# A change to a kernel

A Trainium2 kernel in raw Bass. Each change is traced through the code before it is run; then its result is given, and at the end why.

## The inputs

From the reference program:

~~~python
kernel_name = 'mk_dlrm_tower_d1_rec_r8_9b7a50'
~~~

The reference program's inputs, by name, type and shape:

~~~text
r_bottom_mlp_out: float32 [2048, 128]
ids: int32 [2048, 27]
tbl_0: float32 [1250, 128]
tbl_1: float32 [1250, 128]
tbl_2: float32 [125000, 128]
tbl_3: float32 [1250, 128]
tbl_4: float32 [1000, 128]
tbl_5: float32 [1250, 128]
tbl_6: float32 [12500, 128]
tbl_7: float32 [1000, 128]
tbl_8: float32 [1250, 128]
tbl_9: float32 [1000, 128]
tbl_10: float32 [1250, 128]
tbl_11: float32 [1000, 128]
tbl_12: float32 [1000, 128]
tbl_13: float32 [1250, 128]
tbl_14: float32 [1250, 128]
tbl_15: float32 [1000, 128]
tbl_16: float32 [1250, 128]
tbl_17: float32 [12500, 128]
tbl_18: float32 [12500, 128]
tbl_19: float32 [12500, 128]
tbl_20: float32 [1000, 128]
tbl_21: float32 [1250, 128]
tbl_22: float32 [12500, 128]
tbl_23: float32 [1250, 128]
tbl_24: float32 [1000, 128]
tbl_25: float32 [12500, 128]
tbl_26: float32 [12500, 128]
W_top1: float32 [607, 512]
b_top1: float32 [512]
W_top2: float32 [512, 256]
b_top2: float32 [256]
W_top3: float32 [256, 1]
~~~

## The kernel

This version passes the check below. Parts that the changes do not touch are left out, as marked.

~~~python
from contextlib import ExitStack
import concourse.bass as bass
from concourse import mybir
F32 = mybir.dt.float32
F32R = mybir.dt.float32r
I32 = mybir.dt.int32
U32 = mybir.dt.uint32
ALU = mybir.AluOpType
ACT = mybir.ActivationFunctionType
P = 128
QUADS = 4
QS = P // QUADS
HALF = 2 * P
BANK = 512
BANKS = 5
SELECTED = 10
SPAN = 8
RING = 5
TILE_SLOTS = 2
ID_SLOTS = 10
STAGE_OF = [0, 1, 2, 3, 0, 1, 2, 3, 0, 1]
# ... lines 22 to 26 left out
def dlrm_tower(nc, bottom, ids, sel_ids, gather_tables, select_tables, w_top1, b_top1, w_top2, b_top2, w_top3, out):
    B, D = bottom.shape
    NGA, NSEL = len(gather_tables), len(select_tables)
    NF = NGA + NSEL
    HALVES = B // HALF
    TILES = 2 * HALVES
    PAIRS = NF * (NF - 1) // 2
    H1, H2 = w_top1.shape[1], w_top2.shape[1]
    M1, M2 = H1 // P, H2 // P
    QN = HALF // QUADS
    assert D == P and w_top1.shape[0] == D + PAIRS + D and NF < QS and M1 == 4 and M2 == 2
    NG = NF - 1
# ... lines 39 to 45 stand in the diff
        k, g = f * (f - 1) // 2, 0
        while g < f:
            n = min(f - g, P - k % P)
            PACKS.append((f, g, n, k // P, k % P))
            k, g = k + n, g + n
    PACKS.sort(key=lambda pack: -pack[3])
    PACKS_OF = [len([pack for pack in PACKS if pack[3] == c]) for c in range(CH)]
# ... lines 53 to 56 left out
    NGR = -(-NGA // 4)
    GROUPS = [list(range(g * NGA // NGR, (g + 1) * NGA // NGR)) for g in range(NGR)]
    shapes = sorted({t.shape[0] for t in select_tables})
    FOURS = []
    for rows in shapes:
# ... lines 62 to 65 left out
    CHUNKS = [table_chunks(t.shape[0])[1] for t in select_tables]
    CHUNK_AT = [sum(CHUNKS[:i]) for i in range(NSEL)]
    TWOS = [(four[a:a + 2], k, chunks) for four, k, chunks in FOURS for a in range(0, len(four), 2)]
    TWOS = TWOS[:1] + TWOS[-1:] + TWOS[1:-2] + [([i], k, chunks) for four, k, chunks in TWOS[-2:-1] for i in four]
    TABLE_ORDER = [i for two, _, _ in TWOS for i in two]
    PIECE = BANK // D
    PIECES = [(TABLE_ORDER.index(i), a, min(PIECE, CHUNKS[i] - a)) for two, _, chunks in TWOS for a in range(0, chunks, PIECE) for i in two]
    SPLIT_BY = [max(p for p, (x, _, _) in enumerate(PIECES) if x == n) + 1 for n in range(NSEL)]
    PIECES_OF = [[p for p, (n, _, _) in enumerate(PIECES) if TABLE_ORDER[n] in two] for two, _, _ in TWOS]
    PIECE_AT = {(n, a): p for p, (n, a, _) in enumerate(PIECES)}
    SETS = [TWOS] + [FOURS] * (HALVES - 1)
    ONEHOTS = [[(j, c) for j, (_, _, chunks) in enumerate(sets) for c in range(chunks)] for sets in SETS]
    OH_AT = [sum(len(one) for one in ONEHOTS[:h]) for h in range(HALVES + 1)]
    ROW_IDS = sorted({c for _, _, c in FOURS})
    ROW_AT = {c: sum(x for x in ROW_IDS if x < c) for c in ROW_IDS}
    GRAMS = P // QUADS // SPAN
    TWO = QUADS // 2
    SIDE = P // 2
    ROWS = SIDE + TWO * NF
    COLS = TWO * NG
    def rows_behind(h, j):
# ... lines 87 to 128 stand in the diff
    ids_v = ids.rearrange("(n p) f -> p n f", p=P)
    bottom_v = bottom.rearrange("(m b p) d -> m p b d", b=HALF // P, p=P)
    out_v = out.rearrange("(m s t b) one -> t m s (b one)", s=QUADS, t=2, b=QS)
    grams = nc.dram_tensor("grams", [TILES, QUADS, NF, NG, QS], F32, kind="Internal").ap()
    with ExitStack() as ctx:
        def sb(name, shape, dt=F32):
            return ctx.enter_context(nc.sbuf_tensor(name, shape, dt))
        def sem(name):
            return ctx.enter_context(nc.semaphore(name))
        ident = sb("ident", [P, P])
        row_id = sb("row_id", [P, sum(ROW_IDS)], I32)
        ids_all = sb("ids_all", [P, ID_SLOTS, NGA], I32)
        ids_bc = sb("ids_bc", [P, NSEL, HALF], I32)
        onehot = sb("onehot", [P, RING, 4 * HALF], F32R)
        tab_hi = sb("tab_hi", [P, sum(CHUNKS), D], F32R)
        tab_lo = sb("tab_lo", [P, sum(CHUNKS), D], F32R)
        emb = sb("emb", [P, TILE_SLOTS, NGA, D])
# ... lines 146 to 152 stand in the diff
        w1_hi = sb("w1_hi", [P, CH + 1, H1], F32R)
# ... lines 154 to 180 stand in the diff
        ident_ready = sem("ident_ready")
        table_staged = [sem(f"table_staged_{i}") for i in range(1 + max(STAGE_OF))]
# ... lines 183 to 196 stand in the diff
        h1_hi_ready = sem("h1_hi_ready")
        weights_loaded = sem("weights_loaded")
        gathered = [[sem(f"gathered_{t}_{g}") for g in range(NGR)] for t in range(TILE_SLOTS)]
        onehot_ready = sem("onehot_ready")
        onehot_used = sem("onehot_used")
        filled = sem("filled")
        freed = [sem(f"freed_{b}") for b in range(BANKS)]
        grammed = sem("grammed")
        extracted = sem("extracted")
        stored = sem("stored")
        packs_loaded = [sem(f"packs_loaded_{c}") for c in range(CH)]
        packs_pool = [sem(f"packs_pool_{c}") for c in range(CH)]
        packed_hi_ready = sem("packed_hi_ready")
        packed_split = sem("packed_split")
        bot_loaded = sem("bot_loaded")
        bottom_hi_ready = sem("bottom_hi_ready")
        y_stored = sem("y_stored")
        block = ctx.enter_context(nc.Block())
        def bank(*key):
            return work[:, use[key][0], :]
        def is_filled(eng, *key):
            eng.wait_ge(filled, fill[key])
        def is_freed(eng, *key):
            eng.wait_ge(freed[use[key][0]], use[key][1] + 1)
# ... lines 221 to 230 left out
        def _(sp):
            sp.dma_start(ids_all[:, 0:2, :], ids_v[:, 0:2, :]).then_inc(ids_loaded[0], 16)
            for n, i in enumerate(TABLE_ORDER):
                if i in SET_START:
                    j = SET_START.index(i)
                    two = slice(i, i + len(TWOS[j][0]))
                    sp.dma_start(ids_bc[:, two, :], sel_ids[0][:, two, :].to_broadcast([P, len(TWOS[j][0]), HALF])).then_inc(ids_bc_first[j], 16)
                ahead = [x for x in range(n) if STAGE_OF[x] == STAGE_OF[n]]
                if ahead:
                    sp.wait_ge(table_hi, ahead[-1] + 1)
                    sp.wait_ge(table_lo, SPLIT_BY[ahead[-1]])
                k, chunks = table_chunks(select_tables[i].shape[0])
                for part in (slice(0, k // 16 * 16), slice(k // 16 * 16, k)):
                    sp.dma_start(stage[STAGE_OF[n]][part, 0:chunks * D],
# ... lines 245 to 280 stand in the diff
            is_freed(sp, "y", 0)
            sp.dma_start(out_v[0], y_rows[0:HALVES, :].rearrange("m (s b) -> m s b", s=QUADS)).then_inc(y_stored, 16)
            sp.wait_ge(y_stored, 32)
        @block.gpsimd
        def _(pool):
            for c in ROW_IDS:
# ... lines 287 to 308 left out
        def _(pe):
# ... lines 310 to 314 left out
            def select(h, j):
                four, k, chunks = SETS[h][j]
                banks = [take_bank("select", h, j, b) for b in range(-(-len(four) // 2))]
                for c in range(chunks):
                    at = OH_AT[h] + ONEHOTS[h].index((j, c))
                    pe.wait_ge(onehot_ready, at + 1)
                    for i, f in enumerate(four):
                        if h == 0 and c == 0:
                            pe.wait_ge(table_hi, TABLE_ORDER.index(f) + 1)
                        if h == 0 and c % PIECE == 0:
                            pe.wait_ge(table_lo, PIECE_AT[TABLE_ORDER.index(f), c] + 1)
# ... lines 326 to 331 left out
            def rows(t, groups):
                for g in groups:
                    features = GROUPS[g]
                    pe.wait_ge(gathered[t % TILE_SLOTS][g], (t // TILE_SLOTS + 1) * 16 * len(features))
                    out = take_bank("rows", t, g)
                    for j, f in enumerate(features):
                        last = nc.tensor.transpose(out[:, j * P:(j + 1) * P], emb[:, t % TILE_SLOTS, f, :], ident[:, :])
                    last.then_inc(filled, 1)
            def products(t, us):
                for b, n in enumerate(upto["gram", t]):
                    pe.wait_ge(freed[b], n)
                for u in us:
                    n = t * GRAMS + u
                    if n >= 2:
                        pe.wait_ge(extracted, n - 1)
# ... lines 347 to 353 stand in the diff
            def bottom_rows(h):
                pe.wait_ge(bot_loaded, (h + 1) * 16)
                out = take_bank("bottom", h)
                for b in range(HALF // P):
                    last = nc.tensor.transpose(out[:, b * P:(b + 1) * P], bot[:, b, :], ident[:, :])
# ... lines 359 to 365 stand in the diff
                    k, at = X_ROWS[c], h % 2 * ODD_AT if c == CH else PAIRS_AT + c
                    if c == CH:
                        is_freed(pe, "bottom", h)
                    else:
                        pe.wait_ge(packed_split, h * CH + n)
                    for m, out in enumerate(blocks):
                        cols = slice(m * P, (m + 1) * P)
                        nc.tensor.matmul(out, w1_hi[0:k, c, cols], x_hi[0:k, at, :], start=(n == 0 and m % 2 == 0), stop=False, skip_group_check=True)
                        nc.tensor.matmul(out, w1_hi[0:k, c, cols], x_lo[0:k, at, :], start=False, stop=False, skip_group_check=True)
                        last = nc.tensor.matmul(out, w1_lo[0:k, c, cols], x_hi[0:k, at, :], start=False, stop=(n == CH), skip_group_check=True)
                        if n == CH and m % 2:
                            last.then_inc(filled, 1)
            def mlp2(h):
                if h == 0:
                    pe.wait_ge(weights_loaded, 16 * 2)
                    pe.wait_ge(w2_split, 1)
                for m in range(M2):
                    out = take_bank("mlp2", h, m)[:, 0:HALF]
                    for c in range(M1):
                        if m == 0:
                            is_freed(pe, "mlp1", h, c // 2)
                        cols, at = slice(m * P, (m + 1) * P), H1_AT[c]
                        nc.tensor.matmul(out, w2_hi[:, c, cols], x_hi[:, at, :], start=(c == 0), stop=False)
                        nc.tensor.matmul(out, w2_hi[:, c, cols], x_lo[:, at, :], start=False, stop=False)
                        last = nc.tensor.matmul(out, w2_lo[:, c, cols], x_hi[:, at, :], start=False, stop=(c == M1 - 1))
                    last.then_inc(filled, 1)
            def mlp3(h):
                out = take_bank("mlp3", h, 0)
                for c in range(M2):
                    is_freed(pe, "mlp2", h, c)
                    for t in range(HALF // P):
                        last = nc.tensor.matmul(out[:, t:t + 1], h2[:, c, t * P:(t + 1) * P], w3[:, c:c + 1],
# ... lines 398 to 416 stand in the diff
            mlp1(HALVES - 1, X_ORDER[:1])
            mlp2(HALVES - 2)
            mlp1(HALVES - 1, X_ORDER[1:])
            mlp3(HALVES - 2)
            mlp2(HALVES - 1)
            mlp3(HALVES - 1)
            out = take_bank("y", 0)
            is_freed(pe, "mlp3", HALVES - 1, 0)
            nc.tensor.transpose(out[0:TILES, 0:P], y, ident[:, :]).then_inc(filled, 1)
# ... lines 426 to 432 stand in the diff
            dve.memset(ident[:, :], 0.0).then_inc(ident_zeroed, 1)
            dve.wait_ge(row_id_ready, len(ROW_IDS))
            nc.vector.tensor_copy(row_idf[:, :], row_id[:, :]).then_inc(row_idf_ready, 1)
            dve.wait_ge(row_idf_ready, 1)
            def split_piece(p):
                n, a, count = PIECES[p]
                i = TABLE_ORDER[n]
                rows = slice(CHUNK_AT[i] + a, CHUNK_AT[i] + a + count)
                dve.wait_ge(piece_hi, p + 1)
                nc.vector.tensor_tensor(tab_lo[0:K, rows, :].rearrange("p c d -> p (c d)"), stage[STAGE_OF[n]][0:K, a * D:(a + count) * D],
                                        hi_banks[0:K, p % 2, 0:count * D], ALU.subtract).then_inc(table_lo, 1)
            def one_hot(h, n):
                j, c = ONEHOTS[h][n]
                four, k, chunks = SETS[h][j]
# ... lines 447 to 481 stand in the diff
                    at = H1_AT[2 * b]
                    dve.wait_ge(h1_hi_ready, h * (M1 // 2) + b + 1)
                    nc.vector.scalar_tensor_tensor(out=x_lo[:, at:at + 2, :].rearrange("p m n -> p (m n)"), in0=bank("mlp1", h, b), scalar=0.0,
                                                   in1=x_hi[:, at:at + 2, :].bitcast(F32).rearrange("p m n -> p (m n)"),
                                                   op0=ALU.max, op1=ALU.subtract).then_inc(freeing("mlp1", h, b), 1)
            def relu_last():
                h = HALVES - 2
                for b in range(M1 // 2):
                    at = H1_AT[2 * b]
                    is_filled(dve, "mlp1", h, b)
                    nc.vector.tensor_scalar(x_hi[:, at:at + 2, :].rearrange("p m n -> p (m n)"), bank("mlp1", h, b), 0.0, None, ALU.max).then_inc(h1_hi_ready, 1)
                split_h1(h)
            def relu2_last():
                h = HALVES - 2
                for m in range(M2):
                    is_filled(dve, "mlp2", h, m)
                    nc.vector.tensor_scalar(h2[:, m, :], bank("mlp2", h, m)[:, 0:HALF], b2[:, m:m + 1], 0.0, ALU.add, ALU.max).then_inc(freeing("mlp2", h, m), 1)
            def round_last(c):
# ... lines 500 to 503 left out
                nc.vector.tensor_copy(x_hi[0:k, PAIRS_AT + c, :], packed[0:k, c, :]).then_inc(packed_hi_ready, 1)
            def split_packed(h):
                for n, c in enumerate(X_ORDER[1:]):
                    if h + 1 == HALVES:
                        round_last(c)
                    k = X_ROWS[c]
                    dve.wait_ge(packed_hi_ready, h * CH + n + 1)
                    nc.vector.tensor_tensor(x_lo[0:k, PAIRS_AT + c, :], packed[0:k, c, :], x_hi[0:k, PAIRS_AT + c, :].bitcast(F32), ALU.subtract).then_inc(packed_split, 1)
            def split_bottom(h):
                at = h % 2 * ODD_AT
# ... lines 514 to 539 stand in the diff
            split_h1(HALVES - 1)
        @block.scalar
        def _(act):
            def round_piece(p):
                n, a, count = PIECES[p]
                act.wait_ge(table_staged[STAGE_OF[n]], 32 * STAGE_OF[:n + 1].count(STAGE_OF[n]))
                if p >= 2:
                    act.wait_ge(table_lo, p - 1)
                nc.scalar.copy(hi_banks[0:K, p % 2, 0:count * D].bitcast(F32R), stage[STAGE_OF[n]][0:K, a * D:(a + count) * D]).then_inc(piece_hi, 1)
            def round_table(n):
                i = TABLE_ORDER[n]
                rows = slice(CHUNK_AT[i], CHUNK_AT[i] + CHUNKS[i])
                nc.scalar.copy(tab_hi[0:K, rows, :].rearrange("p c d -> p (c d)"), stage[STAGE_OF[n]][0:K, 0:CHUNKS[i] * D]).then_inc(table_hi, 1)
            def round_first(j):
                for p in PIECES_OF[j][:2]:
                    round_piece(p)
                round_table(PIECES[PIECES_OF[j][0]][0])
            def round_others(j):
                if len(TWOS[j][0]) > 1:
# ... lines 559 to 578 stand in the diff
                act.wait_ge(grammed, n + 1)
                if t:
                    act.wait_ge(stored, 16 * QUADS * t)
                nc.scalar.copy(inter[0:ROWS, :, u * SPAN:(u + 1) * SPAN],
                               gram[0:ROWS, n % 2, :, 0:COLS].rearrange("f q g -> f g q")).then_inc(extracted, 1)
            def round_packed(h):
# ... lines 585 to 593 stand in the diff
                    nc.scalar.copy(x_hi[0:k, PAIRS_AT + c, :], packed[0:k, c, :]).then_inc(packed_hi_ready, 1)
            def round_bottom(h):
                is_filled(act, "bottom", h)
                if h > 1:
                    is_filled(act, "mlp1", h - 2, 1)
                nc.scalar.copy(x_hi[:, h % 2 * ODD_AT, :].rearrange("d (t s b) -> d t s b", t=2, s=QUADS), by_tile("bottom", h)).then_inc(bottom_hi_ready, 1)
            def relu1(h):
                for b in range(M1 // 2):
                    at = H1_AT[2 * b]
                    is_filled(act, "mlp1", h, b)
                    nc.scalar.activation(x_hi[:, at:at + 2, :].rearrange("p m n -> p (m n)"), bank("mlp1", h, b), ACT.Relu).then_inc(h1_hi_ready, 1)
            def relu2(h, ms=range(M2)):
                if h == 0:
                    act.wait_ge(weights_loaded, 16 * 2)
                for m in ms:
                    is_filled(act, "mlp2", h, m)
                    nc.scalar.activation(h2[:, m, :], bank("mlp2", h, m)[:, 0:HALF], ACT.Relu, bias=b2[:, m:m + 1]).then_inc(freeing("mlp2", h, m), 1)
# ... lines 611 to 650 stand in the diff
            load_packs(act, HALVES - 1, ACT_PACKS, packs_loaded)
            relu1(last)
            result(last - 1)
            relu2(last)
            result(last)
            is_filled(act, "y", 0)
            nc.scalar.copy(y_rows, bank("y", 0)[0:TILES, 0:P]).then_inc(freeing("y", 0), 1)
            is_freed(act, "y", 0)
            act.dma_start(out_v[1], y_rows[HALVES:, :].rearrange("m (s b) -> m s b", s=QUADS)).then_inc(y_stored, 16)
NF = 27
D = 128
def kernel(**inputs):
# ... lines 663 to 668 left out
    def take(name, a):
        a = _np.ascontiguousarray(a)
        arrays[f"in_{name}"] = a
        return nc.dram_tensor(f"in_{name}", a.shape, _mybir.dt.from_np(a.dtype), kind="ExternalInput").ap()
# ... lines 673 to 682 left out
    sel_ids = ids[:, selected].reshape(-1, HALF, SELECTED).transpose(0, 2, 1)
    sel_ids = _np.concatenate([sel_ids, _np.zeros_like(sel_ids[:1])])[:, None]
# ... lines 685 to 692 left out
~~~

## The check

Each version is built for the chip and then run in the instruction-level simulator with its race detector on. The run must end, and the outputs must be finite and agree with the reference within bounds. A version can fail by a data race, a semaphore race, a deadlock, NaN or inf, wrong values, a read of memory that it has not written, or a refusal by the build. The simulator fills memory that was never written with NaN and refuses most reads of bytes that still belong to an earlier tile.

## Change 1, to the kernel above

~~~diff
--- before.py
+++ after.py
@@ -39,7 +39,7 @@
     PAIR_ROWS = [min(P, PAIRS - a) for a in range(0, PAIRS, P)]
     CH = len(PAIR_ROWS)
     X_ORDER = [CH] + list(reversed(range(CH)))
-    ONES = -(-PAIR_ROWS[-1] // QS) * QS
+    ONES = PAIR_ROWS[-1]
     X_ROWS = PAIR_ROWS[:-1] + [ONES + 1, D]
     PACKS = []
     for f in range(1, NF):
@@ -87,42 +87,78 @@
         if h:
             return {len(FOURS) - 2: range(NGR - 1), len(FOURS) - 1: range(NGR - 1, NGR)}.get(j, range(0))
         return range(j - 1, NGR if j == len(TWOS) - 1 else j) if 0 < j <= NGR else range(0)
-    def bottom_behind(h):
-        return len(FOURS) - 1 if h else len(TWOS) - 1
-    assert len(TWOS) - 1 <= NGR and len(FOURS) > 1
+    assert len(TWOS) - 1 <= NGR and len(FOURS) == 3 and HALVES > 3
     SET_START = [four[0] for four, _, _ in TWOS]
     use, fill, used, upto = {}, {}, [0] * BANKS, {}
-    def take(*key):
+    def claim(*key):
         n = use["next"] = use.get("next", -1) + 1
         use[key] = (n % BANKS, used[n % BANKS])
         used[n % BANKS] += 1
-        if key[0] != "select" and key[:2] != ("mlp1", HALVES - 1):
-            fill[key] = len(fill) + 1
+    def signal(*key):
+        fill[key] = len(fill) + 1
+    def take(*key):
+        claim(*key)
+        signal(*key)
+    def take_select(h, j):
+        for b in range(-(-len(SETS[h][j][0]) // 2)):
+            claim("select", h, j, b)
+    def take_rows(t, groups=range(NGR)):
+        for g in groups:
+            take("rows", t, g)
+    def take_gram(t):
+        upto["gram", t] = list(used)
     def take_mlp(h, *layers):
         for layer in layers:
             for m in range({"mlp1": 2, "mlp2": M2, "mlp3": 1}[layer]):
                 take(layer, h, m)
-    for h in range(HALVES):
-        for j, (four, _, _) in enumerate(SETS[h]):
-            for b in range(-(-len(four) // 2)):
-                take("select", h, j, b)
-            for g in rows_behind(h, j):
-                take("rows", 2 * h, g)
-            if j == bottom_behind(h):
-                take("bottom", h)
-        upto["gram", 2 * h] = list(used)
-        if h > 1:
-            take_mlp(h - 2, "mlp2", "mlp3")
-        for g in range(NGR):
-            take("rows", 2 * h + 1, g)
-        upto["gram", 2 * h + 1] = list(used)
-        if 0 < h < HALVES - 1:
+    def claim_mlp1(h):
+        for m in range(2):
+            claim("mlp1", h, m)
+    def signal_mlp1(h):
+        for m in range(2):
+            signal("mlp1", h, m)
+    for j in range(len(SETS[0])):
+        take_select(0, j)
+        take_rows(0, rows_behind(0, j))
+    take("bottom", 0)
+    take_gram(0)
+    take_select(1, 0)
+    take_rows(1)
+    take_gram(1)
+    take_select(1, 1)
+    take_select(1, 2)
+    take_rows(2)
+    take_gram(2)
+    take_select(2, 0)
+    take_rows(3)
+    take_gram(3)
+    take("bottom", 1)
+    take_select(2, 1)
+    take_select(2, 2)
+    take_rows(4)
+    take_gram(4)
+    take_mlp(0, "mlp1", "mlp2")
+    claim_mlp1(1)
+    take_mlp(0, "mlp3")
+    signal_mlp1(1)
+    take_rows(5)
+    take("bottom", 2)
+    take_gram(5)
+    for h in range(3, HALVES):
+        for j in range(len(SETS[h])):
+            take_select(h, j)
+            take_rows(2 * h, rows_behind(h, j))
+        take("bottom", h)
+        take_gram(2 * h)
+        take_mlp(h - 2, "mlp2", "mlp3")
+        take_rows(2 * h + 1)
+        take_gram(2 * h + 1)
+        if h < HALVES - 1:
             take_mlp(h - 1, "mlp1")
     take_mlp(HALVES - 2, "mlp1")
-    take_mlp(HALVES - 1, "mlp1")
+    claim_mlp1(HALVES - 1)
     take_mlp(HALVES - 2, "mlp2")
-    for m in range(2):
-        fill["mlp1", HALVES - 1, m] = len(fill) + 1
+    signal_mlp1(HALVES - 1)
     take_mlp(HALVES - 2, "mlp3")
     take_mlp(HALVES - 1, "mlp2", "mlp3")
     take("y", 0)
@@ -146,7 +182,11 @@
         embT = sb("embT", [P, 2, P, NF])
         inter = sb("inter", [P, COLS, QS])
         misc = sb("misc", [P, (CH + 1) * HALF])
-        with nc.sbuf_tensor("raw_hi", [P, M1 + 2, HALF], F32) as raw_hi, nc.sbuf_tensor("raw_lo", [P, M1 + 2, HALF], F32) as raw_lo:
+        with (nc.sbuf_tensor("raw_hi", [P, M1 + 2, HALF], F32) as raw_hi, nc.sbuf_tensor("raw_lo", [P, M1 + 1, HALF], F32) as raw_lo,
+              nc.sbuf_tensor("embT_first", [P, 2, P, NF], F32) as embT_first):
+            pass
+        with (nc.sbuf_tensor("raw_x", [P, 2, M1 + 2, HALF], F32), nc.sbuf_tensor("raw_w1", [P, 2, CH + 1, H1], F32) as raw_w1,
+              nc.sbuf_tensor("raw_w2", [P, 2, M1, H2], F32) as raw_w2):
             pass
         x_hi = sb("x_hi", [P, M1 + 2, HALF], F32R)
         x_lo = sb("x_lo", [P, M1 + 2, HALF], F32R)
@@ -154,27 +194,30 @@
         w1_lo = sb("w1_lo", [P, CH + 1, H1], F32R)
         w2_hi = sb("w2_hi", [P, M1, H2], F32R)
         w2_lo = sb("w2_lo", [P, M1, H2], F32R)
+        h2 = sb("h2", [P, M2, HALF])
         small = sb("small", [P, 2 * M2])
         w3, b2 = small[:, 0:M2], small[:, M2:2 * M2]
-        h2 = sb("h2", [P, M2, HALF])
+        assert 2 * P * NF <= HALF + 2 * (CH + 1) * H1 + 2 * M1 * H2 + M2 * HALF
         y = row_id[:, 0:TILES].bitcast(F32)
         y_rows = misc[0:TILES, CH * HALF:CH * HALF + P]
         packed = misc[:, 0:CH * HALF].rearrange("p (c n) -> p c n", c=CH)
         bot = misc[:, CH * HALF:(CH + 1) * HALF].rearrange("p (b d) -> p b d", d=D)
         PAIRS_AT, ODD_AT, H1_AT = 2, M1 + 1, [3, 4, 1, 2]
-        stage = [misc, inter[:, :, :].rearrange("p c n -> p (c n)")] + [raw[:, 1:, :].rearrange("p c n -> p (c n)") for raw in (raw_hi, raw_lo)]
+        stage = [misc, inter[:, :, :].rearrange("p c n -> p (c n)"), raw_hi[:, 1:, :].rearrange("p c n -> p (c n)"),
+                 raw_lo[:, :, :].rearrange("p c n -> p (c n)")]
         assert max(CHUNKS) * D <= min(COLS * QS, (M1 + 1) * HALF) and D * (HALF // P) == HALF and CH == 3 and len(TABLE_ORDER) == len(STAGE_OF)
         assert all(CHUNKS[i] * D <= (CH + 1) * HALF for n, i in enumerate(TABLE_ORDER) if STAGE_OF[n] == 0)
-        w1_bot = [packed[:, 0:2, :].rearrange("p c n -> p (c n)"), h2[:, :, :].rearrange("p m n -> p (m n)")]
-        w1_raw = [stage[3][:, c * H1:(c + 1) * H1] for c in range(2)] + [w1_bot[1]]
-        w2_raw = stage[2][:, 0:M1 * H2]
+        def tile_embT(t):
+            return (embT_first if t in (2, 3) else embT)[:, t % 2, :, :]
+        def half_embT(h):
+            return embT_first if h == 1 else embT
         work = ctx.enter_context(nc.psum_tensor("work", [P, BANKS, BANK], F32))
         row_idf = ctx.enter_context(nc.psum_tensor("row_idf", [P, sum(ROW_IDS)], F32))
         gram = ctx.enter_context(nc.psum_tensor("gram", [P, 2, SPAN, SIDE], F32))
         hi_banks = gram[:, :, :, :].rearrange("p n q c -> p n (q c)")
         ids_loaded = [sem("ids_loaded_first"), sem("ids_loaded_second"), sem("ids_loaded_rest")]
         ids_bc_first = [sem(f"ids_bc_first_{j}") for j in range(len(TWOS))]
-        ids_bc_loaded = sem("ids_bc_loaded")
+        ids_bc_loaded = [sem(f"ids_bc_loaded_{j}") for j in range(len(FOURS))]
         row_id_ready = sem("row_id_ready")
         row_idf_ready = sem("row_idf_ready")
         ident_zeroed = sem("ident_zeroed")
@@ -183,14 +226,11 @@
         table_hi = sem("table_hi")
         table_lo = sem("table_lo")
         piece_hi = sem("piece_hi")
-        w1_bot_loaded = sem("w1_bot_loaded")
-        w1_loaded = [sem(f"w1_loaded_{c}") for c in range(CH)]
+        w1_loaded = [sem(f"w1_loaded_{c}") for c in range(CH + 1)]
         w2_loaded = sem("w2_loaded")
         w1_bot_summed = sem("w1_bot_summed")
         w1_hi_ready = sem("w1_hi_ready")
         w1_split = sem("w1_split")
-        w1_padded = sem("w1_padded")
-        ones_zeroed = sem("ones_zeroed")
         ones_ready = sem("ones_ready")
         w2_hi_ready = sem("w2_hi_ready")
         w2_split = sem("w2_split")
@@ -245,36 +285,54 @@
                                  select_tables[i].rearrange("(p c) d -> p (c d)", c=chunks)[part, :]).then_inc(table_staged[STAGE_OF[n]], 16)
                 if n == 3:
                     sp.dma_start(ids_all[:, 2:, :], ids_v[:, 2:ID_SLOTS, :]).then_inc(ids_loaded[1], 16)
-            raw_last = max(n for n, to in enumerate(STAGE_OF) if to > 1)
-            sp.wait_ge(table_hi, raw_last + 1)
-            sp.wait_ge(table_lo, SPLIT_BY[raw_last])
-            for c in range(2):
-                sp.dma_start(w1_raw[c], w_top1[D + c * P:D + (c + 1) * P, :]).then_inc(w1_loaded[c], 16)
-            sp.dma_start(w2_raw.rearrange("p (c n) -> p c n", n=H2), w_top2.rearrange("(c p) n -> p c n", p=P)).then_inc(w2_loaded, 16)
-            sp.wait_ge(table_hi, NSEL)
-            sp.wait_ge(table_lo, len(PIECES))
-            sp.dma_start(bot[:, :, :], bottom_v[0]).then_inc(bot_loaded, 16)
-            sp.wait_ge(w1_padded, 1)
-            sp.dma_start(w1_raw[2][0:PAIR_ROWS[2], :], w_top1[D + 2 * P:D + PAIRS, :]).then_inc(w1_loaded[2], 16)
-            sp.dma_start(w1_raw[2][ONES:ONES + 1, :], b_top1.rearrange("(o n) -> o n", o=1)).then_inc(w1_loaded[2], 16)
+            def load_ids(h, j):
+                four = FOURS[j][0]
+                some = slice(four[0], four[-1] + 1)
+                sp.dma_start(ids_bc[:, some, :], sel_ids[h][:, some, :].to_broadcast([P, len(four), HALF])).then_inc(ids_bc_loaded[j], 16)
+            def load_weights():
+                for c in X_ORDER:
+                    if c == CH:
+                        sp.dma_start(raw_w1[:, 1, CH, :], w_top1[0:D, :]).then_inc(w1_loaded[CH], 16)
+                        sp.dma_start(raw_w1[:, 0, CH, :], w_top1[D + PAIRS:, :]).then_inc(w1_loaded[CH], 16)
+                    else:
+                        sp.dma_start(raw_w1[0:PAIR_ROWS[c], 1, c, :], w_top1[D + c * P:D + c * P + PAIR_ROWS[c], :]).then_inc(w1_loaded[c], 16)
+                    if c == CH - 1:
+                        sp.dma_start(raw_w1[ONES:ONES + 1, 1, c, :], b_top1.rearrange("(o n) -> o n", o=1)).then_inc(w1_loaded[c], 16)
+                sp.dma_start(raw_w2[:, 1, :, :], w_top2.rearrange("(c p) n -> p c n", p=P)).then_inc(w2_loaded, 16)
             def store(t):
                 sp.wait_ge(extracted, (t + 1) * GRAMS)
                 for q in range(QUADS):
                     row, col = q // TWO * SIDE + q % TWO * NF, q % TWO * NG
                     sp.dma_start(grams[t, q, 1:NF, :, :], inter[row + 1:row + NF, col:col + NG, :]).then_inc(stored, 16)
                 sp.wait_ge(stored, 16 * QUADS * (t + 1))
+            for j, (four, _, _) in enumerate(FOURS):
+                sp.wait_ge(onehot_ready, max(n for n, (two, _) in enumerate(ONEHOTS[0]) if SETS[0][two][0][0] in four) + 1)
+                load_ids(1, j)
+            sp.wait_ge(table_hi, NSEL)
+            sp.wait_ge(table_lo, len(PIECES))
+            sp.dma_start(bot[:, :, :], bottom_v[0]).then_inc(bot_loaded, 16)
             for h in range(HALVES):
-                if h + 1 < HALVES:
-                    sp.wait_ge(onehot_ready, OH_AT[h + 1])
-                    sp.dma_start(ids_bc[:, :, :], sel_ids[h + 1].to_broadcast([P, NSEL, HALF])).then_inc(ids_bc_loaded, 16)
                 store(2 * h)
+                if 1 < h < HALVES - 1:
+                    for j in range(len(FOURS)):
+                        sp.wait_ge(onehot_ready, OH_AT[h] + max(n for n, one in enumerate(ONEHOTS[h]) if one[0] == j) + 1)
+                        load_ids(h + 1, j)
                 if 2 * h + 2 == TILES - ID_SLOTS:
                     is_filled(sp, "rows", 2 * h + 1, NGR - 1)
                     sp.dma_start(ids_all[:, 0:2 * h + 2, :], ids_v[:, ID_SLOTS:, :]).then_inc(ids_loaded[2], 16)
-                if h + 1 < HALVES:
+                if h != 1 and h + 1 < HALVES:
                     is_filled(sp, "bottom", h)
                     sp.dma_start(bot[:, :, :], bottom_v[h + 1]).then_inc(bot_loaded, 16)
                 store(2 * h + 1)
+                if h == 0:
+                    for j in range(len(FOURS)):
+                        sp.wait_ge(onehot_ready, OH_AT[1] + max(n for n, one in enumerate(ONEHOTS[1]) if one[0] == j) + 1)
+                        load_ids(2, j)
+                    sp.wait_ge(ones_ready, 1)
+                elif h == 1:
+                    load_weights()
+                    is_filled(sp, "bottom", 1)
+                    sp.dma_start(bot[:, :, :], bottom_v[2]).then_inc(bot_loaded, 16)
                 if h:
                     sp.wait_ge(packed_split, CH * h)
                 load_packs(sp, h, PACKS if h + 1 < HALVES else SP_PACKS, packs_loaded)
@@ -347,7 +405,7 @@
                     for q in range(SPAN):
                         a = (u * SPAN + q) * QUADS
                         for side in range(2):
-                            two = embT[:, t % 2, a + side * TWO:a + (side + 1) * TWO, :]
+                            two = tile_embT(t)[:, a + side * TWO:a + (side + 1) * TWO, :]
                             last = nc.tensor.matmul(gram[side * SIDE:side * SIDE + TWO * NF, n % 2, q, 0:COLS], two.rearrange("d s f -> d (s f)"),
                                                     two[:, :, 0:NG], start=True, stop=True)
                     last.then_inc(grammed, 1)
@@ -359,7 +417,7 @@
                 last.then_inc(filled, 1)
             def mlp1(h, chunks=X_ORDER):
                 if h == 0:
-                    pe.wait_ge(w1_split, 3)
+                    pe.wait_ge(w1_split, CH + 1)
                 blocks = [(take_bank if X_ORDER[0] in chunks else bank)("mlp1", h, m // 2)[:, m % 2 * HALF:(m % 2 + 1) * HALF] for m in range(M1)]
                 for c in chunks:
                     n = X_ORDER.index(c)
@@ -398,19 +456,45 @@
                                                 start=(c == 0 and t == 0), stop=(c == M2 - 1), skip_group_check=True)
                 last.then_inc(filled, 1)
             pe.wait_ge(ident_ready, 1)
-            for h in range(HALVES):
-                for j in range(len(SETS[h])):
+            for j in range(len(TWOS)):
+                select(0, j)
+                rows(0, rows_behind(0, j))
+            bottom_rows(0)
+            select(1, 0)
+            products(0, range(GRAMS))
+            rows(1, range(NGR))
+            select(1, 1)
+            products(1, range(GRAMS))
+            select(1, 2)
+            rows(2, range(NGR))
+            products(2, range(GRAMS))
+            select(2, 0)
+            rows(3, range(NGR))
+            products(3, range(GRAMS))
+            bottom_rows(1)
+            select(2, 1)
+            select(2, 2)
+            rows(4, range(NGR))
+            products(4, range(GRAMS // 2))
+            mlp1(0)
+            products(4, range(GRAMS // 2, GRAMS))
+            mlp2(0)
+            mlp1(1, X_ORDER[:1])
+            mlp3(0)
+            mlp1(1, X_ORDER[1:])
+            rows(5, range(NGR))
+            bottom_rows(2)
+            products(5, range(GRAMS))
+            for h in range(3, HALVES):
+                for j in range(len(FOURS)):
                     select(h, j)
                     rows(2 * h, rows_behind(h, j))
-                    if j == bottom_behind(h):
-                        bottom_rows(h)
-                if h > 1:
-                    mlp2(h - 2)
+                bottom_rows(h)
+                mlp2(h - 2)
                 products(2 * h, range(GRAMS))
-                if h > 1:
-                    mlp3(h - 2)
+                mlp3(h - 2)
                 rows(2 * h + 1, range(NGR))
-                if 0 < h < HALVES - 1:
+                if h < HALVES - 1:
                     mlp1(h - 1)
                 products(2 * h + 1, range(GRAMS))
             mlp1(HALVES - 2)
@@ -426,7 +510,7 @@
         def rows_out(eng, copy, t, g):
             f, k = GROUPS[g][0], len(GROUPS[g])
             is_filled(eng, "rows", t, g)
-            copy(embT[:, t % 2, :, f:f + k],
+            copy(tile_embT(t)[:, :, f:f + k],
                  bank("rows", t, g)[:, 0:k * P].rearrange("d (f n) -> d n f", n=P)).then_inc(freeing("rows", t, g), 1)
         @block.vector
         def _(dve):
@@ -447,35 +531,24 @@
                 at = OH_AT[h] + n
                 if h == 0 and c == 0:
                     dve.wait_ge(ids_bc_first[j], 16)
-                elif n == 0:
-                    dve.wait_ge(ids_bc_loaded, 16 * h)
+                elif h and c == 0:
+                    dve.wait_ge(ids_bc_loaded[j], 16 * h)
                 if at >= RING:
                     dve.wait_ge(onehot_used, at - RING + 1)
                 width = len(four) * HALF
                 nc.vector.tensor_tensor(onehot[0:k, at % RING, 0:width],
                                         ids_bc[0:k, four[0]:four[-1] + 1, :].rearrange("p i n -> p (i n)"),
                                         row_idf[0:k, ROW_AT[chunks] + c:ROW_AT[chunks] + c + 1].to_broadcast([k, width]), ALU.is_equal).then_inc(onehot_ready, 1)
-            def split_w1_bottom():
-                dve.wait_ge(w1_bot_loaded, 32)
-                nc.vector.tensor_tensor(w1_bot[0], w1_bot[0], w1_bot[1], ALU.add).then_inc(w1_bot_summed, 1)
-                dve.wait_ge(w1_bot_summed, 1)
-                dve.memset(w1_bot[1][ONES - QS:ONES + 1, :], 0.0).then_inc(w1_padded, 1)
-                dve.memset(packed[ONES - QS:ONES, CH - 1, :], 0.0).then_inc(ones_zeroed, 1)
-                dve.memset(packed[ONES:ONES + 1, CH - 1, :], 1.0).then_inc(ones_ready, 1)
-                nc.vector.tensor_copy(w1_hi[:, CH, :], w1_bot[0]).then_inc(w1_hi_ready, 1)
-                dve.wait_ge(w1_hi_ready, 1)
-                nc.vector.tensor_tensor(w1_lo[:, CH, :], w1_bot[0], w1_hi[:, CH, :].bitcast(F32), ALU.subtract).then_inc(w1_split, 1)
             def split_w1(c):
                 k = X_ROWS[c]
-                dve.wait_ge(w1_loaded[c], 32 if c == 2 else 16)
-                nc.vector.tensor_copy(w1_hi[0:k, c, :], w1_raw[c][0:k, :]).then_inc(w1_hi_ready, 1)
-                dve.wait_ge(w1_hi_ready, c + 2)
-                nc.vector.tensor_tensor(w1_lo[0:k, c, :], w1_raw[c][0:k, :], w1_hi[0:k, c, :].bitcast(F32), ALU.subtract).then_inc(w1_split, 1)
+                if c == CH:
+                    dve.wait_ge(w1_loaded[c], 32)
+                    nc.vector.tensor_tensor(raw_w1[:, 1, c, :], raw_w1[:, 1, c, :], raw_w1[:, 0, c, :], ALU.add).then_inc(w1_bot_summed, 1)
+                dve.wait_ge(w1_hi_ready, X_ORDER.index(c) + 1)
+                nc.vector.tensor_tensor(w1_lo[0:k, c, :], raw_w1[0:k, 1, c, :], w1_hi[0:k, c, :].bitcast(F32), ALU.subtract).then_inc(w1_split, 1)
             def split_w2():
-                dve.wait_ge(w2_loaded, 16)
-                nc.vector.tensor_copy(w2_hi[:, :, :].rearrange("p c n -> p (c n)"), w2_raw).then_inc(w2_hi_ready, 1)
                 dve.wait_ge(w2_hi_ready, 1)
-                nc.vector.tensor_tensor(w2_lo[:, :, :].rearrange("p c n -> p (c n)"), w2_raw,
+                nc.vector.tensor_tensor(w2_lo[:, :, :].rearrange("p c n -> p (c n)"), raw_w2[:, 1, :, :].rearrange("p c n -> p (c n)"),
                                         w2_hi[:, :, :].bitcast(F32).rearrange("p c n -> p (c n)"), ALU.subtract).then_inc(w2_split, 1)
             def split_h1(h):
                 for b in range(M1 // 2):
@@ -514,26 +587,42 @@
                 dve.wait_ge(bottom_hi_ready, h + 1)
                 nc.vector.tensor_tensor(x_lo[:, at, :].rearrange("d (t s b) -> d t s b", t=2, s=QUADS), by_tile("bottom", h),
                                         x_hi[:, at, :].bitcast(F32).rearrange("d (t s b) -> d t s b", t=2, s=QUADS), ALU.subtract).then_inc(freeing("bottom", h), 1)
-            for h in range(HALVES):
-                for n, (j, c) in enumerate(ONEHOTS[h]):
-                    if h > 1 and n == RING:
+            for n, (j, c) in enumerate(ONEHOTS[0]):
+                one_hot(0, n)
+                if c % PIECE == PIECE - 1 or c == SETS[0][j][2] - 1:
+                    for i in SETS[0][j][0]:
+                        split_piece(PIECE_AT[TABLE_ORDER.index(i), c // PIECE * PIECE])
+            for n in range(len(ONEHOTS[1])):
+                one_hot(1, n)
+                if n == RING:
+                    split_bottom(0)
+                    dve.wait_ge(table_hi, NSEL)
+                    dve.memset(packed[ONES // QS * QS:ONES + 1, CH - 1, :], 1.0).then_inc(ones_ready, 1)
+            for n, (j, c) in enumerate(ONEHOTS[2]):
+                if (j, c) == (1, 0):
+                    split_packed(0)
+                    for g in range(1, NGR, 2):
+                        rows_out(dve, nc.vector.tensor_copy, 3, g)
+                one_hot(2, n)
+            split_bottom(1)
+            for c in X_ORDER:
+                split_w1(c)
+            split_w2()
+            split_h1(0)
+            split_packed(1)
+            split_h1(1)
+            for g in range(1, NGR, 2):
+                rows_out(dve, nc.vector.tensor_copy, 5, g)
+            split_bottom(2)
+            for h in range(3, HALVES):
+                for n in range(len(ONEHOTS[h])):
+                    if h > 3 and n == RING:
                         split_h1(h - 2)
                     one_hot(h, n)
-                    if h == 0 and (c % PIECE == PIECE - 1 or c == SETS[0][j][2] - 1):
-                        for i in SETS[0][j][0]:
-                            split_piece(PIECE_AT[TABLE_ORDER.index(i), c // PIECE * PIECE])
-                if h == 0:
-                    split_w1_bottom()
                 split_bottom(h)
-                if h:
-                    split_packed(h - 1)
-                if h == 0:
-                    for c in range(CH):
-                        split_w1(c)
+                split_packed(h - 1)
                 for g in range(1, NGR, 2):
                     rows_out(dve, nc.vector.tensor_copy, 2 * h + 1, g)
-                if h == 0:
-                    split_w2()
             relu_last()
             split_packed(HALVES - 1)
             relu2_last()
@@ -559,20 +648,27 @@
                     round_table(PIECES[PIECES_OF[j][-1]][0])
                 for p in PIECES_OF[j][2:]:
                     round_piece(p)
-            def load_weights():
-                act.wait_ge(table_lo, len(PIECES))
-                act.dma_start(w1_bot[0], w_top1[0:D, :]).then_inc(w1_bot_loaded, 16)
-                act.dma_start(w1_bot[1], w_top1[D + PAIRS:, :]).then_inc(w1_bot_loaded, 16)
+            def load_small():
                 with nc.allow_non_contiguous_dma(reason="a few hundred elements"):
                     act.dma_start(w3[:, :], w_top3.rearrange("(c p) one -> p (c one)", p=P)).then_inc(weights_loaded, 16)
                     act.dma_start(b2[:, :], b_top2.rearrange("(c p) -> p c", p=P)).then_inc(weights_loaded, 16)
+            def round_w1(c):
+                k = X_ROWS[c]
+                if c == CH:
+                    act.wait_ge(w1_bot_summed, 1)
+                else:
+                    act.wait_ge(w1_loaded[c], 32 if c == CH - 1 else 16)
+                nc.scalar.copy(w1_hi[0:k, c, :], raw_w1[0:k, 1, c, :]).then_inc(w1_hi_ready, 1)
+            def round_w2():
+                act.wait_ge(w2_loaded, 16)
+                nc.scalar.copy(w2_hi[:, :, :].rearrange("p c n -> p (c n)"), raw_w2[:, 1, :, :].rearrange("p c n -> p (c n)")).then_inc(w2_hi_ready, 1)
             def select_out(h, j):
                 four, k, chunks = SETS[h][j]
                 act.wait_ge(onehot_used, OH_AT[h] + max(x for x, one in enumerate(ONEHOTS[h]) if one[0] == j) + 1)
                 for b in range(-(-len(four) // 2)):
                     two = four[2 * b:2 * b + 2]
                     f, n = NGA + two[0], len(two)
-                    nc.scalar.copy(embT[:, :, :, f:f + n], bank("select", h, j, b)[:, 0:n * HALF].rearrange("d (f i p) -> d i p f", f=n, p=P)
+                    nc.scalar.copy(half_embT(h)[:, :, :, f:f + n], bank("select", h, j, b)[:, 0:n * HALF].rearrange("d (f i p) -> d i p f", f=n, p=P)
                                    ).then_inc(freeing("select", h, j, b), 1)
             def extract(t, u):
                 n = t * GRAMS + u
@@ -585,9 +681,7 @@
                 if h:
                     is_filled(act, "mlp2", h - 1, M2 - 1)
                 else:
-                    act.wait_ge(ones_zeroed, 1)
                     act.wait_ge(ones_ready, 1)
-                    act.wait_ge(w2_split, 1)
                 for c in X_ORDER[1:]:
                     k = X_ROWS[c]
                     act.wait_ge(packs_loaded[c], 16 * PACKS_OF[c] * (h + 1))
@@ -611,40 +705,77 @@
             def result(h):
                 is_filled(act, "mlp3", h, 0)
                 nc.scalar.copy(y.rearrange("p (t m) -> p t m", t=2)[:, :, h], bank("mlp3", h, 0)[:, 0:HALF // P]).then_inc(freeing("mlp3", h, 0), 1)
-            for h in range(HALVES):
-                if h:
-                    act.wait_ge(grammed, 2 * h * GRAMS)
-                if h == 0:
-                    round_first(0)
-                    round_others(0)
-                    round_first(1)
-                for j in range(len(SETS[h])):
-                    if h == 0 and j + 1 < len(TWOS):
-                        round_others(j + 1)
+            def rows_even(t):
+                for g in range(0, NGR, 2):
+                    rows_out(act, nc.scalar.copy, t, g)
+            def rows_all(t):
+                for g in range(NGR):
+                    rows_out(act, nc.scalar.copy, t, g)
+            def extract_all(t):
+                for u in range(GRAMS):
+                    extract(t, u)
+            round_first(0)
+            round_others(0)
+            round_first(1)
+            for j in range(len(TWOS)):
+                if j + 1 < len(TWOS):
+                    round_others(j + 1)
+                select_out(0, j)
+                if j + 2 < len(TWOS):
+                    round_first(j + 2)
+                elif j + 2 == len(TWOS):
+                    load_small()
+                for g in rows_behind(0, j):
+                    rows_out(act, nc.scalar.copy, 0, g)
+            round_bottom(0)
+            select_out(1, 0)
+            extract_all(0)
+            rows_all(1)
+            select_out(1, 1)
+            extract_all(1)
+            select_out(1, 2)
+            rows_all(2)
+            extract_all(2)
+            round_packed(0)
+            select_out(2, 0)
+            rows_even(3)
+            extract_all(3)
+            round_bottom(1)
+            select_out(2, 1)
+            select_out(2, 2)
+            for c in X_ORDER:
+                round_w1(c)
+            round_w2()
+            rows_all(4)
+            for u in range(GRAMS // 2):
+                extract(4, u)
+            relu1(0)
+            for u in range(GRAMS // 2, GRAMS):
+                extract(4, u)
+            relu2(0)
+            round_packed(1)
+            result(0)
+            relu1(1)
+            rows_even(5)
+            round_bottom(2)
+            extract_all(5)
+            for h in range(3, HALVES):
+                act.wait_ge(grammed, 2 * h * GRAMS)
+                for j in range(len(FOURS)):
                     select_out(h, j)
-                    if h == 0:
-                        if j + 2 < len(TWOS):
-                            round_first(j + 2)
-                        elif j + 2 == len(TWOS):
-                            load_weights()
                     for g in rows_behind(h, j):
                         rows_out(act, nc.scalar.copy, 2 * h, g)
-                    if j == bottom_behind(h):
-                        round_bottom(h)
-                if h:
-                    round_packed(h - 1)
+                round_bottom(h)
+                round_packed(h - 1)
                 for u in range(GRAMS):
                     extract(2 * h, u)
-                    if h > 1 and u < M2:
+                    if u < M2:
                         relu2(h - 2, [u])
-                if h > 1:
-                    result(h - 2)
-                for g in range(0, NGR, 2):
-                    rows_out(act, nc.scalar.copy, 2 * h + 1, g)
-                if 0 < h < HALVES - 1:
+                result(h - 2)
+                rows_even(2 * h + 1)
+                if h < HALVES - 1:
                     relu1(h - 1)
-                for u in range(GRAMS):
-                    extract(2 * h + 1, u)
+                extract_all(2 * h + 1)
             last = HALVES - 1
             act.wait_ge(packed_split, CH * last)
             act.wait_ge(stored, 16 * QUADS * TILES)
~~~

### Trace

1. Hunks in order.
 - `ONES`, `X_ROWS`: bias row moves to `PAIR_ROWS[-1]`.
 - Claim tables: `claim`/`signal` split, explicit order for halves 0 to 2.
 - SBUF aliases: `embT_first`, `raw_w1`, `raw_w2`, shorter `raw_lo`, `h2` placed before `small`.
 - `stage[3]`, `tile_embT`, `half_embT`; semaphores `ids_bc_loaded[j]`, `w1_loaded[CH]`; `w1_bot_loaded`, `w1_padded`, `ones_zeroed` removed.
 - SP: ids per group, weights loaded after tile 3, bottom loads moved.
 - PE: `tile_embT`, `w1_split` of CH + 1, unrolled order.
 - DVE: `one_hot` waits, `split_w1`, `split_w2`, ones memset, unrolled order.
 - ACT: `round_w1`, `round_w2`, `load_small`, unrolled order.

2. Bias row. NF = 27 gives PAIRS = 351, rows [128, 128, 95], so ONES = 95 and X_ROWS = [128, 128, 96, 128]. `dve.memset(packed[ONES // QS * QS:ONES + 1, CH - 1, :], 1.0)` covers partitions 64 to 95, starting on a quadrant. The packs overwrite 64 to 94, and SP runs `sp.wait_ge(ones_ready, 1)` before `load_packs` of half 0. Row 95 stays 1.0 in later halves. The weight side puts `b_top1` on row 95, with `w1_loaded[2]` awaited at 32. The two sides agree.

3. Does that memset hit `misc` while it is still `stage[0]`? DVE waits `table_hi` for NSEL, so ACT's table reads are done; ACT's piece reads were each awaited through `piece_hi`; DVE's own reads of `stage[0]` are covered by the same `table_hi` wait, since ACT's `round_piece` waited `table_lo` 20 before the last `round_table`. The bottom DMA uses other columns. No overlap in time.

4. SBUF addresses in fp32 per partition from `x_hi`: `x_hi` 0–1536, `x_lo` 1536–3072, `w1_hi` 3072–5120, `w1_lo` 5120–7168, `w2_hi` 7168–8192, `w2_lo` 8192–9216, `h2` 9216–9728, then `small`. `raw_hi` takes 1536 and `raw_lo` 1280, so `embT_first` is 2816–9728: its 6912 equals the assert's 256 + 4096 + 2048 + 512. `raw_x` takes 3072, so `raw_w1[:, 0]` is `w1_hi`, `raw_w1[:, 1]` is `w1_lo`, and `raw_w2` sits on `w2_hi`/`w2_lo`. `small` is untouched, so the early `load_small` is safe.

5. `stage[3]` now begins at `x_lo[0]`, which `split_bottom(0)` writes. It waits for `bottom_hi_ready` 1, raised by an ACT copy behind every `round_table`; the Trainium skill calls the ScalarE queue strict FIFO. DVE's piece splits of `stage[3]` are covered by the same wait, since ACT's `round_piece` waited for them through `table_lo` before that copy. Closed.

6. `embT_first` covers `x_lo[5]`, the odd bottom slot. `split_bottom(1)` writes there after `bottom_hi_ready` 2. ACT raises that in `round_bottom(1)`, after `extract_all(3)`, whose waits reach `grammed` 4·GRAMS = 16. All PE reads of tiles 2 and 3 are finished.

7. Weight loads into the same bytes: SP issues `load_weights()` after `store(3)`, which waits for 16 extracts, hence all grams of tiles 2 and 3. `relu2(0)` on `h2` is later still. The passed region is quiet.

8. Weight split, c = CH: DVE waits 32, sums both raw halves into `raw_w1[:, 1]`, raises `w1_bot_summed`; ACT then overwrites `w1_hi[CH]`, the second summand's bytes, after that sum. DVE waits `w1_hi_ready` 1 and subtracts in place at equal addresses. c = 2, 1, 0 follow with waits 2, 3, 4, and ACT uses the same X_ORDER. ACT waits 32, 16, 16. `w2` is the same form. PE waits 4 and `w2_split`. The same-engine sum-to-subtract read is ordered through ACT's semaphore.

9. Claim order against PE: select(1,0), products 0, rows 1, select(1,1), products 1, select(1,2), rows 2, products 2, select(2,0), rows 3, products 3, bottom 1, select(2,1), select(2,2), rows 4, half of products 4, mlp1(0), mlp2(0), mlp1(1) claimed, mlp3(0), rows 5, bottom 2. The table claims match. `filled` order: mlp1(0) two, mlp2(0) two, mlp3(0) one, mlp1(1) two; `mlp1(1, X_ORDER[:1])` raises none, since the increment needs `n == CH`. `signal_mlp1(1)` after mlp3 matches. `take_gram(1)` precedes select(1,1), as on PE.

10. Can banks deadlock? With mlp1(0) at claim i, mlp1(1)b reuses i, mlp3 reuses i+1, rows 5 groups 0 to 4 reuse mlp2(0)a, b, mlp1(1)a, b and mlp3. DVE frees mlp1(0) in `split_h1(0)`, then `split_packed(1)`, `split_h1(1)`; ACT runs `relu2(0)`, `round_packed(1)`, `result(0)`, `relu1(1)`, `rows_even(5)`. Each wait looks backward on PE. `bottom(1)` is freed only after half 2's one-hots; at most four select banks follow it before rows 4, so its bank is not wanted by a select.

11. Half 1 on DVE: `one_hot(1, 5)` needs one use by select(1,0), which PE issues before products(0). Products(0) needs bottom 0 freed, which follows n = 5. ACT's `round_bottom(0)` precedes `select_out(1, 0)`. No cycle.

12. Half 2: before (1,0) DVE does `split_packed(0)` and odd rows of tile 3. Packs of half 0 need store(0), store(1), half 1's one-hots and ones_ready, all earlier. Rows 3 group 3 reuses select(2,0)'s first bank, freed by ACT before `rows_even(3)`. It moves.

13. SP: `load_ids(1, j)` waits for half 0's last one-hot touching that group; `load_ids(2, j)` likewise with OH_AT[1]; later halves at h ≥ 2. Per-group semaphores carry one DMA at a time, and DVE's 16·h waits match. At h = 1 the bottom load follows the weights, and bottom 2 awaits 48. `load_packs(1)` waits `packed_split` 3.

14. `embT` reuse: `select_out(2, 0)` writes both slots after `extract_all(1)`, so tiles 0 and 1 are consumed; half 3 waits `grammed` 24. `round_packed(1)` overwrites rows 2 to 4 after mlp2(0) is filled; `round_bottom(2)` waits mlp1(0). `split_h1` covers 0, 1, then 2 from h = 4, and `relu_last` takes HALVES − 2.

15. Left out: pool gathers, `load_packs`, `take_bank`, lines 500–503; nothing is assumed about them beyond being unchanged.

16. No fault was found. The riskiest new access is the weight DMA over `embT_first`, closed by `sp.wait_ge(extracted, (t + 1) * GRAMS)` in `store(3)`. The forecast is a pass, with remaining doubt in the long hand-unrolled ordering.

Verdict before the run: it passes the check (chance of passing: 83 in 100).

### Result

The version passed the check.

## Why change 1 passed

A near version failed with a data race:

~~~text
RaceCondition: Single-core race (core 0)
WRITE(misc) without proper synchronization with prior op WRITE(misc) which is DVE instruction #3, but this WRITE is only synchronized with DVE instructions through #0. The current op is SDMA packets on HWDGE queue of SP (qSPDynamicHW) engines 0,1,2,3,4,5,6,7,8,9,10,11,12,13,14,15 (#2 on engine 0).
Prior Instruction I-5422 : DVE Memset wait:S[row_idf_ready]>=1 out=[dt.float32@misc_set+66048:[[1024, 32], [1, 256]]] mode=Const constant=1065353216  update:S[ones_ready]++1
[cut]
~~~

From that version to this one:

~~~diff
--- before.py
+++ after.py
@@ -331,7 +331,4 @@
                     sp.wait_ge(ones_ready, 1)
                 elif h == 1:
-                    for j in range(len(FOURS)):
-                        sp.wait_ge(onehot_ready, OH_AT[2] + max(n for n, one in enumerate(ONEHOTS[2]) if one[0] == j) + 1)
-                        load_ids(3, j)
                     load_weights()
                     is_filled(sp, "bottom", 1)
@@ -591,5 +588,4 @@
                 nc.vector.tensor_tensor(x_lo[:, at, :].rearrange("d (t s b) -> d t s b", t=2, s=QUADS), by_tile("bottom", h),
                                         x_hi[:, at, :].bitcast(F32).rearrange("d (t s b) -> d t s b", t=2, s=QUADS), ALU.subtract).then_inc(freeing("bottom", h), 1)
-            dve.memset(packed[ONES // QS * QS:ONES + 1, CH - 1, :], 1.0).then_inc(ones_ready, 1)
             for n, (j, c) in enumerate(ONEHOTS[0]):
                 one_hot(0, n)
@@ -601,4 +597,6 @@
                 if n == RING:
                     split_bottom(0)
+                    dve.wait_ge(table_hi, NSEL)
+                    dve.memset(packed[ONES // QS * QS:ONES + 1, CH - 1, :], 1.0).then_inc(ones_ready, 1)
             for n, (j, c) in enumerate(ONEHOTS[2]):
                 if (j, c) == (1, 0):
~~~

The riskiest point is the early fill of the ones row. `packed` lies in `misc`, which is also `stage[0]`, filled by SP's table DMAs. The fill covers partitions 64 to 95 of chunk 2. It is safe because DVE first runs `dve.wait_ge(table_hi, NSEL)`. ACT raises `table_hi` only after waiting for `table_staged`, so every staging DMA has landed and ACT's table reads are over. DVE's own piece splits of that buffer, each behind `piece_hi`, are covered by the same wait, since ACT's `round_piece` waits `table_lo` 20 before the last `table_hi`. Afterwards `sp.wait_ge(ones_ready, 1)` holds back the packs.

The near version put `dve.memset(packed[ONES // QS * QS:ONES + 1, CH - 1, :], 1.0)` before the first one-hot, behind `row_idf_ready` only. Its message names that memset (I-5422, 32 rows by 256, constant 1.0) and an unsynchronized SP DMA writing `misc`, likely the first table's staging, which has no wait. Offset 66048 is 64 rows of 1024 plus 512, so it is this row block. The DMA, second in the message, would overwrite the ones; the run stopped at the report, so its outputs are not shown.

The deciding rule comes from the message: two writes to the same bytes on DVE and a DMA queue need an ordering. The code supplies it here.

On a chip. No chip run of this version is shown, and a pass in the simulator leaves that open.

The trace in hindsight. Right, and step 3 decided it: it asked whether the memset hits `misc` while it is still `stage[0]`, and closed on `table_hi`. Step 9 is false in "take_gram(1) precedes select(1,1), as on PE": PE runs `select(1, 1)` before `products(1, range(GRAMS))`, as the step's own list says. It is harmless, since `select_out(1, 1)` writes `embT_first`, which tile 1 does not use. Step 12's "group 3 reuses select(2,0)'s first bank" and step 10's "at most four select banks" rest on the left-out building of `FOURS`. Steps 2 and 4 recount correctly: 351 pairs, ONES 95 (the message's rows agree), 2816 to 9728. The pass settles the remaining doubt about the unrolled order in the simulator only.

To carry over. When a constant fill is moved earlier into a buffer that doubles as DMA staging, check that the filling engine first waits on a signal proving every staging DMA has landed and been read, and that the next writer waits for the fill.
